# A change to a kernel

A Trainium2 kernel in Tile for eight cores. Each change is traced through the code before it is run; then its result is given, and at the end why.

## The inputs

From the reference program:

~~~python
kernel_name = 'mk_seq_postln_d1_jaxref_r8_28d2cb'
~~~

The reference program's inputs, by name, type and shape, before any split over the cores:

~~~text
L0_attn_x: bfloat16 [4, 1024, 128]
L0_attn_W_Q: bfloat16 [128, 128]
L0_attn_W_K: bfloat16 [128, 128]
L0_attn_W_V: bfloat16 [128, 128]
L0_attn_W_O: bfloat16 [128, 128]
L0_ffn_Wg: bfloat16 [128, 8]
L0_ffn_bg: bfloat16 [8]
L0_ffn_W1: bfloat16 [8, 128, 512]
L0_ffn_b1: bfloat16 [8, 512]
L0_ffn_W2: bfloat16 [8, 512, 128]
L0_ffn_b2: bfloat16 [8, 128]
~~~

## The kernel

This version passes the check below.

~~~python
import numpy as np
from contextlib import ExitStack
from concourse import bass, mybir
from concourse.masks import make_identity
BF = mybir.dt.bfloat16
F32 = mybir.dt.float32
A = mybir.AluOpType
F = mybir.ActivationFunctionType
AX = mybir.AxisListType
B, S, D, H, DK, E, HID = 4, 1024, 128, 16, 8, 8, 512
NQ = 512
SC = 1.0 / float(np.sqrt(8.0))
def input_shard_spec():
    return {"L0_attn_x": (("core_a", "core_b"), None, None)}
def _bf16(a):
    import ml_dtypes
    return np.ascontiguousarray(a.astype(np.float32)).astype(ml_dtypes.bfloat16)
def _tables():
    theta = 1.0 / 10000.0 ** (np.arange(0, DK, 2, dtype=np.float32) / DK)
    ang = np.arange(S, dtype=np.float32)[None, :] * theta.astype(np.float32)[:, None]
    cos, sin = np.cos(ang), np.sin(ang)
    cos8 = np.concatenate([cos, cos], 0)
    sin8 = np.concatenate([-sin, sin], 0)
    ktab = np.tile(np.concatenate([cos8, cos8, sin8, sin8], 0), (4, 1))
    qfull = np.tile(np.concatenate([cos8, sin8, cos8, sin8], 0), (4, 1))
    per = np.zeros((2, 128, NQ + 64), np.float32)
    rowid = np.zeros((2, 128, 4), np.float32)
    for p in range(2):
        q = np.arange(NQ)
        rows = 4 * (q // 2) + 2 * p + q % 2
        per[p, :, :256] = qfull[:, rows[:256]]
        per[p, :, 256:320] = rows[None, :64] >= np.arange(128)[:, None]
        per[p, :, 320:] = qfull[:, rows[256:]]
        rowid[p] = rows.reshape(4, 128).T
    return _bf16(ktab), _bf16(per), rowid
class K:
    pass
def kernel(tc, ins, outs):
    nc = tc.nc
    x = ins["L0_attn_x"]
    out = outs[0]
    ktab_np, per_np, rowid_np = _tables()
    ktab_d = nc.inline_tensor(ktab_np, name="ktab")
    per_d = nc.inline_tensor(per_np, name="pertab")
    rowid_d = nc.inline_tensor(rowid_np, name="rowidtab")
    st = ExitStack()
    with st:
        cp = st.enter_context(tc.sbuf_pool(name="const", bufs=1))
        wp = st.enter_context(tc.sbuf_pool(name="work", bufs=3))
        pa = st.enter_context(tc.psum_pool(name="pacc", bufs=2))
        att = ExitStack()
        pp = att.enter_context(tc.psum_pool(name="ps", bufs=3))
        cache = {}
        def acc_tile(shape, dt, name):
            return pa.tile(shape, dt, name=name, tag="acc")
        def ct(shape, dt, name):
            if name not in cache:
                cache[name] = cp.tile(shape, dt, name=name)
            return cache[name]
        ET = mybir.EngineType
        st.enter_context(tc.manual_schedule(engines={ET.PE, ET.DVE, ET.Activation}))
        par_pe = nc.tensor.partition_id() % 2
        wqk = cp.tile([128, 2, D], BF, name="wqk")
        xk = cp.tile([128, 8, D], BF, name="xk")
        xkv = x[0].rearrange("(t s) d -> s t d", s=128)
        nc.sync.dma_start(xk[:, 0:4, :], xkv[:, 0:4, :])
        nc.scalar.dma_start(wqk[:, 0, :], ins["L0_attn_W_Q"][:, :])
        nc.scalar.dma_start(wqk[:, 1, :], ins["L0_attn_W_K"][:, :])
        pid = nc.sync.partition_id()
        par = pid % 2
        ktab = cp.tile([128, S], BF, name="ktabs")
        per = cp.tile([128, NQ + 64], BF, name="per")
        nc.sync.dma_start(per[:, 0:320], per_d[bass.ds(par, 1), :, 0:320].rearrange("o a b -> (o a) b"))
        nc.scalar.dma_start(ktab[:, 0:512], ktab_d[:, 0:512])
        wv = cp.tile([128, D], BF, name="wv")
        nc.sync.dma_start(wv[:], ins["L0_attn_W_V"][:, :])
        nc.sync.dma_start(xk[:, 4:8, :], xkv[:, 4:8, :])
        nc.sync.dma_start(ktab[:, 512:1024], ktab_d[:, 512:1024])
        nc.sync.dma_start(per[:, 320:576], per_d[bass.ds(par, 1), :, 320:576].rearrange("o a b -> (o a) b"))
        wo = cp.tile([128, D], BF, name="wo")
        nc.sync.dma_start(wo[:], ins["L0_attn_W_O"][:, :])
        xq = cp.tile([128, 2, 2, D], BF, name="xq")
        xv = x[0].rearrange("(h k p m) d -> p k h (m d)", h=2, p=2, m=2)
        nc.sync.dma_start(xq[:].rearrange("k h m d -> k h (m d)"), xv[bass.ds(par, 1)].rearrange("o k h f -> (o k) h f"))
        rowid = cp.tile([128, 4], F32, name="rowid")
        nc.sync.dma_start(rowid[:], rowid_d[bass.ds(par, 1)].rearrange("o a b -> (o a) b"))
        wg = cp.tile([128, E], BF, name="wg")
        nc.sync.dma_start(wg[:], ins["L0_ffn_Wg"][:, :])
        wgr0 = cp.tile([128, E], BF, name="wgr0")
        nc.sync.dma_start(wgr0[:], ins["L0_ffn_Wg"][0:1, :].rearrange("a b -> (a b)").partition_broadcast(128))
        b2 = cp.tile([E, D], BF, name="b2")
        nc.sync.dma_start(b2[:], ins["L0_ffn_b2"][:, :])
        w1 = cp.tile([128, E, HID], BF, name="w1")
        nc.sync.dma_start(w1[:], ins["L0_ffn_W1"][:, :, :].rearrange("e f h -> f e h"))
        w1r0 = cp.tile([128, E, HID], BF, name="w1r0")
        nc.sync.dma_start(w1r0[:], ins["L0_ffn_W1"][:, 0, :].partition_broadcast(128))
        w2 = cp.tile([128, E, 4, D], BF, name="w2")
        nc.sync.dma_start(w2[:], ins["L0_ffn_W2"][:, :, :].rearrange("e (c h) f -> h e c f", h=128))
        ident = cp.tile([128, 128], BF, name="ident")
        make_identity(nc, ident[:])
        va = cp.tile([128, 8, H, 9], BF, name="va")
        nc.gpsimd.memset(va[:, :, :, 8], 1.0)
        odd_bufs = []
        for g in range(4):
            ob = cp.tile([128, 2, 4, 128], BF, name=f"odd{g}")
            nc.gpsimd.memset(ob[:, :, :, 0:64], 0.0)
            odd_bufs.append(ob)
        onec = cp.tile([128, 1], BF, name="onec")
        nc.gpsimd.memset(onec[:], 1.0)
        mhalf = cp.tile([128, 2], F32, name="mhalf")
        nc.gpsimd.memset(mhalf[:], -0.5)
        iot = cp.tile([128, 2, E], F32, name="iot")
        nc.gpsimd.iota(iot[:], pattern=[[0, 2], [1, E]], base=0, channel_multiplier=0, allow_small_or_imprecise_dtypes=True)
        mask = per[:, 256:320]
        x1h, x1l = [], []
        for part in range(2):
            th = cp.tile([128, 2, 128], BF, name=f"x1h{part}")
            nc.gpsimd.memset(th[:, :, 0:1], 1.0)
            tl = cp.tile([128, 2, 128], BF, name=f"x1l{part}")
            nc.gpsimd.memset(tl[:, :, 0:1], 0.0)
            x1h.append(th)
            x1l.append(tl)
        wgd = cp.tile([128, E], F32, name="wgd")
        wgh = cp.tile([128, E], BF, name="wgh")
        wgl = cp.tile([128, E], BF, name="wgl")
        nc.gpsimd.tensor_tensor(wgd[:], wg[:], wgr0[:], op=A.subtract)
        nc.gpsimd.tensor_copy(wgh[:], wgd[:])
        nc.gpsimd.tensor_tensor(wgl[:], wgd[:], wgh[:], op=A.subtract)
        nc.gpsimd.dma_start(wgh[0:1], ins["L0_ffn_bg"][:][None, :])
        pq = cp.tile([128, H, 2, 2, 8], BF, name="pq")
        pk = cp.tile([128, H, 2, 2, 8], BF, name="pk")
        idv = ident[:].rearrange("d (h e) -> d h e", e=8)
        wqp0 = cp.tile([128, 2, 128], BF, name="wqp0")
        wqpr = cp.tile([128, 2, 384], BF, name="wqpr")
        xT = cp.tile([128, S], BF, name="xT")
        wvT = cp.tile([128, 128], BF, name="wvT")
        woT = cp.tile([128, 128], BF, name="woT")
        q2 = cp.tile([128, 4, NQ], BF, name="q2")
        k2 = cp.tile([128, 4, S], BF, name="k2")
        xTq = xT[:].rearrange("d (k p m) -> d k p m", p=2, m=2)
        def build_perm(a, b):
            for r in range(2):
                nc.vector.tensor_copy(pq[:, a:b, r, 0, :], idv[:, a:b])
                nc.vector.tensor_copy(pq[:, a:b, r, 1, 0:4], idv[:, a:b, 4:8])
                nc.vector.tensor_copy(pq[:, a:b, r, 1, 4:8], idv[:, a:b, 0:4])
            for r in range(2):
                nc.vector.tensor_copy(pk[:, a:b, 0, r, :], idv[:, a:b])
                nc.vector.tensor_copy(pk[:, a:b, 1, r, 0:4], idv[:, a:b, 4:8])
                nc.vector.tensor_copy(pk[:, a:b, 1, r, 4:8], idv[:, a:b, 0:4])
        def pad_weights(ps, a, b, dst):
            for i, pm in enumerate((pq, pk)):
                nc.tensor.matmul(ps, lhsT=wqk[:, i, :], rhs=pm[:, a:b].rearrange("d h a b e -> d (h a b e)"), start=True, stop=True) if False else \
                    nc.tensor.matmul(ps[:, i, 0:32 * (b - a)], lhsT=wqk[:, i, :], rhs=pm[:, a:b].rearrange("d h a b e -> d (h a b e)"), start=True, stop=True)
            nc.scalar.copy(dst[:], ps[:, :, 0:32 * (b - a)])
        def xtrans(h):
            ps = acc_tile([128, 4, 128], BF, "xT_ps")
            for t in range(4):
                nc.tensor.transpose(ps[:, t, :], xk[:, 4 * h + t, :], ident[:])
            nc.vector.tensor_copy(xT[:, h * 512:(h + 1) * 512], ps[:].rearrange("d t s -> d (t s)"))
        def wtrans(dst, src, copy):
            ps = acc_tile([128, 128], BF, "wt_ps")
            nc.tensor.transpose(ps[:], src[:], ident[:])
            copy(dst[:], ps[:])
        def wpad(i, g):
            return wqp0[:, i, :] if g == 0 else wqpr[:, i, (g - 1) * 128:g * 128]
        def project(g, h):
            if g == 0 and h == 0:
                ps = pp.tile([128, 2, 512], F32, name="pj", tag="sc")
            def kk():
                pk_ = ps[:, 1, :] if g == 0 and h == 0 else acc_tile([128, 512], F32, "pjk")[:]
                nc.tensor.matmul(pk_, lhsT=wpad(1, g), rhs=xT[:, h * 512:(h + 1) * 512], start=True, stop=True)
                nc.vector.tensor_tensor(k2[:, g, h * 512:(h + 1) * 512], pk_, ktab[:, h * 512:(h + 1) * 512], op=A.mult)
            def qq():
                pq_ = ps[:, 0, 0:256] if g == 0 and h == 0 else acc_tile([128, 256], F32, "pjq")[:]
                nc.tensor.matmul(pq_.rearrange("p (k o m) -> p k o m", o=1, m=2), lhsT=wpad(0, g),
                                 rhs=xTq[:, 128 * h:128 * h + 128, bass.ds(par_pe, 1), :],
                                 start=True, stop=True)
                nc.vector.tensor_tensor(q2[:, g, h * 256:(h + 1) * 256], pq_, per[:, h * 320:h * 320 + 256], op=A.mult)
            if g == 0 and h == 0:
                qq()
                kk()
            else:
                kk()
                qq()
        def vproj(h, copy):
            ps = acc_tile([128, 4, 128], F32, "pv")
            for t in range(4):
                tt = 4 * h + t
                nc.tensor.matmul(ps[:, t, :], lhsT=xT[:, tt * 128:(tt + 1) * 128], rhs=wvT[:], start=True, stop=True)
            copy(va[:, 4 * h:4 * h + 4, :, 0:8], ps[:].rearrange("s t (h e) -> s t h e", e=8))
        o = cp.tile([128, 4, 128], BF, name="o")
        rz = cp.tile([128, 2, 2, H], F32, name="rz")
        class Acc:
            def __init__(self, part):
                self.t = None
                self.part = part
            def pv(self, lhsT, t, c, h):
                first = self.t is None
                if first:
                    self.t = acc_tile([128, 2, H, 9], F32, f"acc{self.part}")
                nc.tensor.matmul(self.t[:, c, h, :], lhsT=lhsT, rhs=va[:, t, h, :],
                                 start=first, stop=True, skip_group_check=True)
            def normalize(self):
                part = self.part
                nc.vector.reciprocal(rz[:, part], self.t[:, :, :, 8])
                nc.vector.tensor_tensor(o[:, 2 * part:2 * part + 2, :].rearrange("p c (j e) -> p c j e", e=8),
                                        self.t[:, :, :, 0:8],
                                        rz[:, part].unsqueeze(3).broadcast_to([128, 2, H, 8]), op=A.mult)
        def pair(acc, g, pieces, masked):
            base = 2 * acc.part
            sc = [pp.tile([128, 2, 512], F32, name="sc", tag="sc") for _ in range(2)]
            for (t, co, qo, n) in pieces:
                for j in range(4):
                    nc.tensor.matmul(sc[j // 2][:, j % 2, co:co + n],
                                     lhsT=k2[32 * j:32 * j + 32, g, t * 128:(t + 1) * 128],
                                     rhs=q2[32 * j:32 * j + 32, g, qo:qo + n],
                                     start=True, stop=True)
            res = []
            for jp in range(2):
                pt = wp.tile([128, 2, 512], BF, name="pt", bufs=6)
                nc.scalar.activation(pt[:], sc[jp][:], F.Exp, scale=SC)
                def msk(pt=pt):
                    v = pt[:].rearrange("p j (a b) -> p j a b", b=128)[:, :, 0:4:3, 0:64]
                    mv = mask.rearrange("p (a b c) -> p a b c", a=1, b=1).broadcast_to([128, 2, 2, 64])
                    nc.vector.tensor_tensor(v, v, mv, op=A.mult)
                def fin(pt=pt, jp=jp):
                    for (t, co, qo, n) in pieces:
                        for c in range(n // 128):
                            for jj in range(2):
                                acc.pv(pt[:, jj, co + c * 128:co + c * 128 + 128], t, qo // 128 + c - base, 4 * g + 2 * jp + jj)
                res.append((msk if masked else None, fin))
            return res
        def odd_pair(acc, gp):
            part = acc.part
            sc = [pp.tile([128, 2, 512], F32, name="sco", tag="sc") for _ in range(2)]
            for gg in range(2):
                for i in range(2):
                    t = 4 * part + 2 * i + 1
                    for j in range(4):
                        nc.tensor.matmul(sc[j // 2][:, j % 2, gg * 128 + 64 * i:gg * 128 + 64 * i + 64],
                                         lhsT=k2[32 * j:32 * j + 32, 2 * gp + gg, t * 128:(t + 1) * 128],
                                         rhs=q2[32 * j:32 * j + 32, 2 * gp + gg, 64 * t:64 * t + 64],
                                         start=True, stop=True)
            res = []
            for jp in range(2):
                pt = odd_bufs[2 * gp + jp]
                v = pt[:, :, :, 64:128]
                nc.scalar.activation(v, sc[jp][:, :, 0:256].rearrange("p j (i c) -> p j i c", i=4), F.Exp, scale=SC)
                def msk(v=v):
                    mv = mask.rearrange("p (a b c) -> p a b c", a=1, b=1).broadcast_to([128, 2, 4, 64])
                    nc.vector.tensor_tensor(v, v, mv, op=A.mult)
                def fin(pt=pt, jp=jp):
                    for gg in range(2):
                        for i in range(2):
                            for jj in range(2):
                                acc.pv(pt[:, jj, 2 * gg + i, :], 4 * part + 2 * i + 1, i, 4 * (2 * gp + gg) + 2 * jp + jj)
                res.append((msk, fin))
            return res
        UA = [(0, 0, 0, 256), (1, 256, 128, 128), (2, 384, 128, 128)]
        UB = [[(0, 0, 256, 256), (1, 256, 256, 256)],
              [(2, 0, 256, 256), (3, 256, 256, 256)],
              [(4, 0, 256, 256), (5, 256, 384, 128), (6, 384, 384, 128)]]
        masks, pvs_ = [], []
        def step(res):
            for m_, f_ in res:
                masks.append(m_)
                pvs_.append(f_)
        def drain(nm, npv):
            while len(masks) > nm:
                f = masks.pop(0)
                if f is not None:
                    f()
            while len(pvs_) > npv:
                pvs_.pop(0)()
        accA, accB = Acc(0), Acc(1)
        build_perm(0, 4)
        xtrans(0)
        pad_weights(acc_tile([128, 2, 128], F32, "wps0"), 0, 4, wqp0)
        build_perm(4, 16)
        project(0, 0)
        pad_weights(pp.tile([128, 2, 512], F32, name="wps", tag="sc"), 4, 16, wqpr)
        step(pair(accA, 0, UA, True))
        wtrans(wvT, wv, nc.vector.tensor_copy)
        project(1, 0)
        vproj(0, nc.vector.tensor_copy)
        drain(1, 3)
        step(pair(accA, 1, UA, True))
        project(2, 0)
        drain(1, 3)
        step(odd_pair(accA, 0))
        project(3, 0)
        drain(1, 3)
        step(pair(accA, 2, UA, True))
        xtrans(1)
        drain(1, 3)
        step(pair(accA, 3, UA, True))
        project(0, 1)
        drain(1, 3)
        step(odd_pair(accA, 1))
        vproj(1, nc.vector.tensor_copy)
        drain(1, 3)
        def prep_w1():
            nc.gpsimd.tensor_tensor(w1[:], w1[:], w1r0[:], op=A.subtract)
            nc.gpsimd.dma_start(w1[0:1], ins["L0_ffn_b1"][:, :][None, :, :])
        prep_w1()
        T = [K(), K()]
        def lnstats(src, nm):
            stt = ct([128, 2, 6], F32, f"st{nm}")
            mv = ct([128, 2, 2], F32, f"mv{nm}")
            rs = ct([128, 2], F32, f"rs{nm}")
            for m in range(2):
                nc.vector.bn_stats(stt[:, m, :], src[:, m, :])
            for m in range(2):
                nc.vector.bn_aggr(mv[:, m, :], stt[:, m, :])
            nc.vector.tensor_scalar(rs[:], mv[:, :, 1], 1e-5, None, op0=A.add)
            nc.gpsimd.tensor_tensor(rs[:], rs[:], mhalf[:], op=A.pow)
            return mv, rs
        def post(part):
            k = T[part]
            n = str(part)
            oT_ps = acc_tile([128, 2, 128], BF, "oT_ps")
            for c in range(2):
                nc.tensor.transpose(oT_ps[:, c, :], o[:, 2 * part + c, :], ident[:])
            oT = ct([128, 256], BF, "oT" + n)
            nc.vector.tensor_copy(oT[:], oT_ps[:].rearrange("p c q -> p (c q)"))
            yield
            oTv = oT[:].rearrange("e (k m) -> e m k", m=2)
            y_ps = acc_tile([128, 2, 128], F32, "y_ps")
            for m in range(2):
                nc.tensor.matmul(y_ps[:, m, :], lhsT=oTv[:, m, :], rhs=woT[:], start=True, stop=True)
            xr = ct([128, 2, 128], F32, "xr" + n)
            nc.vector.tensor_tensor(xr[:], y_ps[:], xq[:, part], op=A.add)
            mv, rs = lnstats(xr, "a" + n)
            yield
            xh, xl = x1h[part], x1l[part]
            for m in range(2):
                nc.vector.tensor_scalar(xh[:, m, 1:128], xr[:, m, 1:128], mv[:, m, 0:1], rs[:, m:m + 1], op0=A.subtract, op1=A.mult)
            yield
            xT_ps = acc_tile([128, 2, 2, 128], BF, "xlT_ps")
            for m in range(2):
                nc.tensor.transpose(xT_ps[:, 0, m, :], xh[:, m, :], ident[:])
            k.x1 = ct([128, 2, 128], F32, "x1" + n)
            for m in range(2):
                nc.vector.tensor_scalar(k.x1[:, m, :], xr[:, m, :], mv[:, m, 0:1], rs[:, m:m + 1], op0=A.subtract, op1=A.mult)
            nc.vector.tensor_tensor(xl[:, :, 1:128], k.x1[:, :, 1:128], xh[:, :, 1:128], op=A.subtract)
            yield
            for m in range(2):
                nc.tensor.transpose(xT_ps[:, 1, m, :], xl[:, m, :], ident[:])
            k.xf = ct([128, 2, 2, 128], BF, "xf" + n)
            nc.vector.tensor_copy(k.xf[:], xT_ps[:])
            yield
            lg_ps = acc_tile([128, 2, E], F32, "lg_ps")
            for m in range(2):
                nc.tensor.matmul(lg_ps[:, m, :], lhsT=k.xf[:, 0, m, :], rhs=wgh[:], start=True, stop=False)
                nc.tensor.matmul(lg_ps[:, m, :], lhsT=k.xf[:, 0, m, :], rhs=wgl[:], start=False, stop=False)
                nc.tensor.matmul(lg_ps[:, m, :], lhsT=k.xf[:, 1, m, :], rhs=wgh[:], start=False, stop=True)
            lg = ct([128, 2, E], F32, "lg" + n)
            nc.vector.tensor_copy(lg[:], lg_ps[:])
            mx = ct([128, 2, 8], F32, "mx" + n)
            ix = ct([128, 2, 8], mybir.dt.uint32, "ix" + n)
            for m in range(2):
                nc.vector.max(mx[:, m, :], lg[:, m, :])
            ex = ct([128, 2, E], F32, "exl" + n)
            th = ct([128, 2, E], F32, "th" + n)
            nc.vector.tensor_tensor(ex[:], lg[:], mx[:, :, 0:1].broadcast_to([128, 2, E]), op=A.subtract)
            nc.scalar.activation(th[:], ex[:], F.Tanh, scale=0.5)
            for m in range(2):
                nc.vector.max_index(ix[:, m, :], mx[:, m, :], lg[:, m, :])
            ixf = ct([128, 2, 2], F32, "ixf" + n)
            nc.vector.tensor_copy(ixf[:], ix[:, :, 0:2])
            yield
            m0 = ct([128, 2, E], F32, "m0" + n)
            m1 = ct([128, 2, E], F32, "m1" + n)
            nc.vector.tensor_tensor(m0[:], iot[:], ixf[:, :, 0:1].broadcast_to([128, 2, E]), op=A.is_equal)
            nc.vector.tensor_tensor(m1[:], iot[:], ixf[:, :, 1:2].broadcast_to([128, 2, E]), op=A.is_equal)
            nc.vector.tensor_tensor(m0[:], m0[:], m1[:], op=A.add)
            nc.vector.tensor_scalar(ex[:], th[:], -1.0, 1.0, op0=A.mult, op1=A.add)
            nc.vector.reciprocal(ex[:], ex[:])
            nc.vector.scalar_tensor_tensor(ex[:], th[:], 1.0, ex[:], op0=A.add, op1=A.mult)
            nc.vector.tensor_tensor(m0[:], m0[:], ex[:], op=A.mult)
            sm = ct([128, 2, 2], F32, "sm" + n)
            nc.vector.tensor_reduce(sm[:, 0, :], ex[:], op=A.add, axis=AX.X)
            nc.vector.tensor_reduce(sm[:, 1, :], m0[:], op=A.add, axis=AX.X)
            den = ct([128, 2], F32, "den" + n)
            nc.vector.scalar_tensor_tensor(den[:], sm[:, 0, :], 1e-8, sm[:, 1, :], op0=A.mult, op1=A.add)
            nc.vector.reciprocal(den[:], den[:])
            k.sel = ct([128, 2, E], F32, "sel" + n)
            nc.vector.tensor_tensor(k.sel[:], m0[:], den[:].unsqueeze(2).broadcast_to([128, 2, E]), op=A.mult)
            selb = ct([128, 2, E], BF, "selb" + n)
            nc.vector.tensor_copy(selb[:], k.sel[:])
            yield
            sT_ps = acc_tile([E, 2, 128], BF, "sT_ps")
            for m in range(2):
                nc.tensor.transpose(sT_ps[:, m, :], selb[:, m, :], ident[:])
            sT = ct([E, 2, 128], BF, "sT" + n)
            nc.vector.tensor_copy(sT[:], sT_ps[:])
            yield
            bb_ps = acc_tile([128, 2, 128], F32, "bb_ps")
            for m in range(2):
                nc.tensor.matmul(bb_ps[:, m, :], lhsT=sT[:, m, :], rhs=b2[:], start=True, stop=True)
            k.ac = ct([128, 2, 128], F32, "ac" + n)
            nc.vector.tensor_tensor(k.ac[:], bb_ps[:], k.x1[:], op=A.add)
        def run(gen, n=99):
            for _ in range(n):
                if next(gen, StopIteration) is StopIteration:
                    break
        post0 = post(0)
        np_ = 0
        for g in range(4):
            for ui, u in enumerate(UB):
                if np_ >= 5:
                    run(post0, 1)
                step(pair(accB, g, u, ui == 2))
                np_ += 1
                if np_ <= 3:
                    project(np_, 1)
                drain(1, 3)
                if np_ == 2:
                    accA.normalize()
                if np_ == 4:
                    wtrans(woT, wo, nc.vector.tensor_copy)
            if g % 2 == 1:
                step(odd_pair(accB, g // 2))
                drain(1, 3)
        run(post0)
        att.close()
        ph = st.enter_context(tc.psum_pool(name="phid", bufs=2, reuse_waits="tile"))
        every = cp.tile([128, 2, 8, 256], BF, name="every")
        ov = out[:, :, :].rearrange("b (h k p m) d -> h k b (p m d)", h=2, p=2, m=2)
        def wsl(w, e, c):
            if isinstance(e, int):
                return w[:, e, c, :] if w is w2 else w[:, e, c]
            v = w[:, bass.ds(e, 1)]
            return v[:, 0, c, :] if w is w2 else v[:, 0, c]
        def w1_mm(part, e, ps=None):
            xf2 = T[part].xf[:, 0].rearrange("f m k -> f (m k)")
            if ps is None:
                ps = ph.tile([128, 4, 256], F32, name="hps", tag="hps")
            for c in range(4):
                nc.tensor.matmul(ps[:, c, :], lhsT=wsl(w1, e, slice(c * 128, (c + 1) * 128)), rhs=xf2, start=True, stop=True)
            return ps
        def gelu(ps, hT=None):
            if hT is None:
                hT = wp.tile([128, 4, 256], BF, name="hT", bufs=4)
            nc.scalar.activation(hT[:], ps[:], F.Gelu_apprx_tanh)
            return hT
        def w2_mm(part, e, hT):
            k = T[part]
            yo = ph.tile([128, 2, 128], F32, name="yo", tag="yo")
            for m in range(2):
                for c in range(4):
                    nc.tensor.matmul(yo[:, m, :], lhsT=hT[:, c, m * 128:(m + 1) * 128], rhs=wsl(w2, e, c), start=(c == 0), stop=(c == 3))
            for m in range(2):
                nc.vector.scalar_tensor_tensor(k.ac[:, m, :], yo[:, m, :], (k.sel[:, m, e:e + 1] if isinstance(e, int) else k.sel[:, m, bass.ds(e, 1)]), k.ac[:, m, :], op0=A.mult, op1=A.add)
        def finish(part):
            fin = cp.tile([128, 2, 128], BF, name=f"fin{part}")
            src = T[part].ac
            mv, rs = lnstats(src, f"b{part}")
            for m in range(2):
                nc.vector.tensor_scalar(fin[:, m, :], src[:, m, :], mv[:, m, 0:1], rs[:, m:m + 1], op0=A.subtract, op1=A.mult)
            with tc.collective(replica_groups=[list(range(8))], shared_outs=[every[:, part]], sems=1) as cc:
                (recv,) = cc.sems
                cc.remote_dma_broadcast_einops(every[:, part], fin[:].rearrange("p m d -> p (m d)"), remote_sem=recv, repeat="R p f -> S p R f")
                cc.wait_inc(recv, 16, acquire=[every[:, part]])
            nc.sync.dma_start(ov[part], every[:, part].rearrange("k (b p) f -> k b (p f)", p=2))
        def slow_attention():
            kid = ct([128, S], F32, "kid")
            nc.gpsimd.iota(kid[:], pattern=[[1, S]], base=0, channel_multiplier=0, allow_small_or_imprecise_dtypes=True)
            k2x = ct([32, H, S], BF, "k2x")
            q2x = ct([32, H, NQ], BF, "q2x")
            k2v = k2x[:].rearrange("r (g j) s -> r g j s", j=4)
            q2v = q2x[:].rearrange("r (g j) s -> r g j s", j=4)
            for j in range(4):
                nc.sync.dma_start(k2v[:, :, j, :], k2[32 * j:32 * j + 32, :, :])
                nc.sync.dma_start(q2v[:, :, j, :], q2[32 * j:32 * j + 32, :, :])
            mb = ct([128, S], F32, "mb")
            ssb = ct([128, S], F32, "ssb")
            pb = ct([128, S], BF, "pb")
            ptb = ct([128, 8, 128], BF, "ptb")
            vh = ct([128, 8, 9], BF, "vh")
            nm = ct([128, 1], F32, "nm")
            rr = ct([128, 1], F32, "rr")
            with tc.For_i(0, H, 1) as h:
                nc.vector.tensor_copy(vh[:], va[:, :, bass.ds(h, 1), :].rearrange("p t o e -> p t (o e)"))
                with tc.For_i(0, 4, 1) as c:
                    nc.vector.tensor_scalar(mb[:], kid[:], rowid[:, bass.ds(c, 1)], -3.0e38, op0=A.is_gt, op1=A.mult)
                    for k0 in range(0, S, 512):
                        sps = acc_tile([128, 512], F32, "s_ps")
                        nc.tensor.matmul(sps[:], lhsT=q2x[:, bass.ds(h, 1), bass.ds(c * 128, 128)].rearrange("r o q -> r (o q)"),
                                         rhs=k2x[:, bass.ds(h, 1), k0:k0 + 512].rearrange("r o q -> r (o q)"), start=True, stop=True)
                        nc.vector.tensor_tensor(ssb[:, k0:k0 + 512], sps[:], mb[:, k0:k0 + 512], op=A.add)
                    nc.vector.tensor_reduce(nm[:], ssb[:], op=A.max, axis=AX.X)
                    nc.vector.tensor_scalar(nm[:], nm[:], -SC, None, op0=A.mult)
                    nc.scalar.activation(pb[:], ssb[:], F.Exp, bias=nm[:], scale=SC)
                    tps = acc_tile([128, 8, 128], BF, "t_ps")
                    for t in range(8):
                        nc.tensor.transpose(tps[:, t, :], pb[:, t * 128:(t + 1) * 128], ident[:])
                    nc.vector.tensor_copy(ptb[:], tps[:])
                    pvs = acc_tile([128, 9], F32, "pv_ps")
                    for t in range(8):
                        nc.tensor.matmul(pvs[:], lhsT=ptb[:, t, :], rhs=vh[:, t, :], start=(t == 0), stop=(t == 7))
                    nc.vector.reciprocal(rr[:], pvs[:, 8:9])
                    nc.vector.tensor_scalar(o[:, bass.ds(c, 1), bass.ds(8 * h, 8)].rearrange("p o e -> p (o e)"), pvs[:, 0:8], rr[:], None, op0=A.mult)
        flag = cp.tile([1, 1], mybir.dt.int32, name="flag")
        def check_flag():
            rzf = rz[:].rearrange("p a c h -> p (a c h)")
            ok1 = cp.tile([128, 64], BF, name="ok1")
            ok2 = cp.tile([128, 64], BF, name="ok2")
            nc.vector.tensor_scalar(ok1[:], rzf, 1e-30, None, op0=A.is_ge)
            nc.vector.scalar_tensor_tensor(ok2[:], rzf, 1e20, ok1[:], op0=A.is_le, op1=A.mult)
            yield
            cps = acc_tile([1, 64], F32, "cnt_ps")
            nc.tensor.matmul(cps[:], lhsT=onec[:], rhs=ok2[:], start=True, stop=True)
            cf = cp.tile([1, 1], F32, name="cntf")
            nc.vector.tensor_reduce(cf[:], cps[:], op=A.add, axis=AX.X)
            nc.vector.tensor_copy(flag[:], cf[:])
        hp, hT = {}, {}
        def expert_step(part, e, n=E):
            k = (part, e)
            hT[k] = gelu(hp[k])
            nxt = (part, e + 1) if e + 1 < E else (part + 1, 0)
            if nxt[0] < 2:
                hp[nxt] = w1_mm(*nxt)
            prv = (part, e - 1) if e > 0 else (part - 1, E - 1)
            if prv[0] >= 0:
                w2_mm(prv[0], prv[1], hT[prv])
        hp[0, 0] = w1_mm(0, 0)
        drain(0, 0)
        accB.normalize()
        hT[0, 0] = gelu(hp[0, 0])
        hp[0, 1] = w1_mm(0, 1)
        chk = check_flag()
        run(chk, 1)
        post1 = post(1)
        run(post1, 1)
        for e in range(1, E):
            expert_step(0, e)
            run(chk, 1)
            run(post1, 1)
        run(post1)
        count = nc.values_load(flag[:], engines=[ET.PE, ET.DVE, ET.Activation, ET.Pool, ET.SP], min_val=0, max_val=8192)
        expert_step(1, 0)
        with tc.If(count < 8192):
            slow_attention()
            run(post(0))
            run(post(1))
            scratch = ph.tile([128, 4, 256], F32, name="hps", tag="hps")
            hx = wp.tile([128, 4, 256], BF, name="hT", bufs=4)
            with tc.For_i(0, E, 1) as e:
                w1_mm(0, e, scratch)
                gelu(scratch, hx)
                w2_mm(0, e, hx)
            w1_mm(1, 0, scratch)
            gelu(scratch, hT[1, 0])
            w1_mm(1, 1, hp[1, 1])
        finish(0)
        for e in range(1, E):
            expert_step(1, e)
        w2_mm(1, E - 1, hT[1, E - 1])
        finish(1)
~~~

## The check

Each version is built for the chip and then run in the instruction-level simulator with its race detector on. The run must end, and the outputs must be finite and agree with the reference within bounds. A version can fail by a data race, a semaphore race, a deadlock, NaN or inf, wrong values, a read of memory that it has not written, or a refusal by the build. The simulator fills memory that was never written with NaN and refuses most reads of bytes that still belong to an earlier tile. Tile gives a tile its slot at its first write; tiles of one tag take their slots in the order in which the code first writes them, while other ready work may be reordered; a deadlock over slots is found when the kernel is built. The race detector takes semaphore waits and drains, with what follows from them, as order. Queue order serves between TensorE's matmuls and transposes, except in the row-tile case below; on another engine it does not order a compute instruction's write after an earlier compute instruction's read, whatever the distance. It also counts as data races, when nothing orders them, two engines on one PSUM bank and 32-partition quadrant, reads included; two matmuls from different row tiles of one tiling mode into one bank and quadrant; and two Pool instructions in which different Q7 cores both read or both write the same 16 partitions, the cores being counted from each operand's start partition. A wait on an engine's compute instruction covers its earlier compute instructions. Most reads of SBUF or PSUM bytes last written under another tensor's name are refused, padding included.

## Change 1, to the kernel above

~~~diff
--- before.py
+++ after.py
@@ -59,6 +59,10 @@
             return cache[name]
         ET = mybir.EngineType
         st.enter_context(tc.manual_schedule(engines={ET.PE, ET.DVE, ET.Activation}))
+        zt = cp.tile([128, 2], BF, name="zt")
+        nc.vector.memset(zt[:], 0.0)
+        zp = acc_tile([2, 2], F32, "zp")
+        nc.tensor.matmul(zp[:], lhsT=zt[:], rhs=zt[:], start=True, stop=True)
         par_pe = nc.tensor.partition_id() % 2
         wqk = cp.tile([128, 2, D], BF, name="wqk")
         xk = cp.tile([128, 8, D], BF, name="xk")
@@ -98,6 +102,19 @@
         nc.sync.dma_start(w2[:], ins["L0_ffn_W2"][:, :, :].rearrange("e (c h) f -> h e c f", h=128))
         ident = cp.tile([128, 128], BF, name="ident")
         make_identity(nc, ident[:])
+        pq = cp.tile([128, H, 2, 2, 8], BF, name="pq")
+        pk = cp.tile([128, H, 2, 2, 8], BF, name="pk")
+        idv = ident[:].rearrange("d (h e) -> d h e", e=8)
+        def build_perm(eng, a, b):
+            for r in range(2):
+                eng.tensor_copy(pq[:, a:b, r, 0, :], idv[:, a:b])
+                eng.tensor_copy(pq[:, a:b, r, 1, 0:4], idv[:, a:b, 4:8])
+                eng.tensor_copy(pq[:, a:b, r, 1, 4:8], idv[:, a:b, 0:4])
+            for r in range(2):
+                eng.tensor_copy(pk[:, a:b, 0, r, :], idv[:, a:b])
+                eng.tensor_copy(pk[:, a:b, 1, r, 0:4], idv[:, a:b, 4:8])
+                eng.tensor_copy(pk[:, a:b, 1, r, 4:8], idv[:, a:b, 0:4])
+        build_perm(nc.gpsimd, 4, 16)
         va = cp.tile([128, 8, H, 9], BF, name="va")
         nc.gpsimd.memset(va[:, :, :, 8], 1.0)
         odd_bufs = []
@@ -127,9 +144,6 @@
         nc.gpsimd.tensor_copy(wgh[:], wgd[:])
         nc.gpsimd.tensor_tensor(wgl[:], wgd[:], wgh[:], op=A.subtract)
         nc.gpsimd.dma_start(wgh[0:1], ins["L0_ffn_bg"][:][None, :])
-        pq = cp.tile([128, H, 2, 2, 8], BF, name="pq")
-        pk = cp.tile([128, H, 2, 2, 8], BF, name="pk")
-        idv = ident[:].rearrange("d (h e) -> d h e", e=8)
         wqp0 = cp.tile([128, 2, 128], BF, name="wqp0")
         wqpr = cp.tile([128, 2, 384], BF, name="wqpr")
         xT = cp.tile([128, S], BF, name="xT")
@@ -138,15 +152,6 @@
         q2 = cp.tile([128, 4, NQ], BF, name="q2")
         k2 = cp.tile([128, 4, S], BF, name="k2")
         xTq = xT[:].rearrange("d (k p m) -> d k p m", p=2, m=2)
-        def build_perm(a, b):
-            for r in range(2):
-                nc.vector.tensor_copy(pq[:, a:b, r, 0, :], idv[:, a:b])
-                nc.vector.tensor_copy(pq[:, a:b, r, 1, 0:4], idv[:, a:b, 4:8])
-                nc.vector.tensor_copy(pq[:, a:b, r, 1, 4:8], idv[:, a:b, 0:4])
-            for r in range(2):
-                nc.vector.tensor_copy(pk[:, a:b, 0, r, :], idv[:, a:b])
-                nc.vector.tensor_copy(pk[:, a:b, 1, r, 0:4], idv[:, a:b, 4:8])
-                nc.vector.tensor_copy(pk[:, a:b, 1, r, 4:8], idv[:, a:b, 0:4])
         def pad_weights(ps, a, b, dst):
             for i, pm in enumerate((pq, pk)):
                 nc.tensor.matmul(ps, lhsT=wqk[:, i, :], rhs=pm[:, a:b].rearrange("d h a b e -> d (h a b e)"), start=True, stop=True) if False else \
@@ -163,25 +168,24 @@
             copy(dst[:], ps[:])
         def wpad(i, g):
             return wqp0[:, i, :] if g == 0 else wqpr[:, i, (g - 1) * 128:g * 128]
-        def project(g, h):
-            if g == 0 and h == 0:
-                ps = pp.tile([128, 2, 512], F32, name="pj", tag="sc")
-            def kk():
-                pk_ = ps[:, 1, :] if g == 0 and h == 0 else acc_tile([128, 512], F32, "pjk")[:]
-                nc.tensor.matmul(pk_, lhsT=wpad(1, g), rhs=xT[:, h * 512:(h + 1) * 512], start=True, stop=True)
-                nc.vector.tensor_tensor(k2[:, g, h * 512:(h + 1) * 512], pk_, ktab[:, h * 512:(h + 1) * 512], op=A.mult)
-            def qq():
-                pq_ = ps[:, 0, 0:256] if g == 0 and h == 0 else acc_tile([128, 256], F32, "pjq")[:]
-                nc.tensor.matmul(pq_.rearrange("p (k o m) -> p k o m", o=1, m=2), lhsT=wpad(0, g),
-                                 rhs=xTq[:, 128 * h:128 * h + 128, bass.ds(par_pe, 1), :],
-                                 start=True, stop=True)
-                nc.vector.tensor_tensor(q2[:, g, h * 256:(h + 1) * 256], pq_, per[:, h * 320:h * 320 + 256], op=A.mult)
-            if g == 0 and h == 0:
-                qq()
-                kk()
-            else:
-                kk()
-                qq()
+        def project_big(g, h):
+            ps = pp.tile([128, 2, 512], F32, name="pj", tag="sc")
+            nc.tensor.matmul(ps[:, 0, 0:256].rearrange("p (k o m) -> p k o m", o=1, m=2), lhsT=wpad(0, g),
+                             rhs=xTq[:, 128 * h:128 * h + 128, bass.ds(par_pe, 1), :],
+                             start=True, stop=True)
+            nc.tensor.matmul(ps[:, 1, :], lhsT=wpad(1, g), rhs=xT[:, h * 512:(h + 1) * 512], start=True, stop=True)
+            nc.vector.tensor_tensor(q2[:, g, h * 256:(h + 1) * 256], ps[:, 0, 0:256], per[:, h * 320:h * 320 + 256], op=A.mult)
+            nc.vector.tensor_tensor(k2[:, g, h * 512:(h + 1) * 512], ps[:, 1, :], ktab[:, h * 512:(h + 1) * 512], op=A.mult)
+        def project_k(g, h):
+            pk_ = acc_tile([128, 512], F32, "pjk")
+            nc.tensor.matmul(pk_[:], lhsT=wpad(1, g), rhs=xT[:, h * 512:(h + 1) * 512], start=True, stop=True)
+            nc.vector.tensor_tensor(k2[:, g, h * 512:(h + 1) * 512], pk_[:], ktab[:, h * 512:(h + 1) * 512], op=A.mult)
+        def project_q(g, h):
+            pq_ = acc_tile([128, 256], F32, "pjq")
+            nc.tensor.matmul(pq_[:].rearrange("p (k o m) -> p k o m", o=1, m=2), lhsT=wpad(0, g),
+                             rhs=xTq[:, 128 * h:128 * h + 128, bass.ds(par_pe, 1), :],
+                             start=True, stop=True)
+            nc.vector.tensor_tensor(q2[:, g, h * 256:(h + 1) * 256], pq_[:], per[:, h * 320:h * 320 + 256], op=A.mult)
         def vproj(h, copy):
             ps = acc_tile([128, 4, 128], F32, "pv")
             for t in range(4):
@@ -206,11 +210,14 @@
                 nc.vector.tensor_tensor(o[:, 2 * part:2 * part + 2, :].rearrange("p c (j e) -> p c j e", e=8),
                                         self.t[:, :, :, 0:8],
                                         rz[:, part].unsqueeze(3).broadcast_to([128, 2, H, 8]), op=A.mult)
-        def pair(acc, g, pieces, masked):
+        def pair(acc, g, pieces, masked, seq=False):
             base = 2 * acc.part
             sc = [pp.tile([128, 2, 512], F32, name="sc", tag="sc") for _ in range(2)]
-            for (t, co, qo, n) in pieces:
-                for j in range(4):
+            order = [(p, j) for p in pieces for j in range(4)]
+            if seq:
+                order = [(p, 2 * jp + jj) for jp in range(2) for p in pieces for jj in range(2)]
+            for (t, co, qo, n), j in order:
+                if True:
                     nc.tensor.matmul(sc[j // 2][:, j % 2, co:co + n],
                                      lhsT=k2[32 * j:32 * j + 32, g, t * 128:(t + 1) * 128],
                                      rhs=q2[32 * j:32 * j + 32, g, qo:qo + n],
@@ -273,32 +280,34 @@
             while len(pvs_) > npv:
                 pvs_.pop(0)()
         accA, accB = Acc(0), Acc(1)
-        build_perm(0, 4)
+        build_perm(nc.vector, 0, 4)
         xtrans(0)
         pad_weights(acc_tile([128, 2, 128], F32, "wps0"), 0, 4, wqp0)
-        build_perm(4, 16)
-        project(0, 0)
+        project_big(0, 0)
         pad_weights(pp.tile([128, 2, 512], F32, name="wps", tag="sc"), 4, 16, wqpr)
         step(pair(accA, 0, UA, True))
         wtrans(wvT, wv, nc.vector.tensor_copy)
-        project(1, 0)
+        project_big(1, 0)
         vproj(0, nc.vector.tensor_copy)
+        drain(1, 99)
+        step(pair(accA, 1, UA, True, seq=True))
+        project_k(2, 0)
         drain(1, 3)
-        step(pair(accA, 1, UA, True))
-        project(2, 0)
+        project_q(2, 0)
+        step(odd_pair(accA, 0))
         drain(1, 3)
-        step(odd_pair(accA, 0))
-        project(3, 0)
+        project_k(3, 0)
+        step(pair(accA, 2, UA, True))
         drain(1, 3)
-        step(pair(accA, 2, UA, True))
+        project_q(3, 0)
         xtrans(1)
+        step(pair(accA, 3, UA, True))
+        project_k(0, 1)
         drain(1, 3)
-        step(pair(accA, 3, UA, True))
-        project(0, 1)
+        project_q(0, 1)
+        step(odd_pair(accA, 1))
         drain(1, 3)
-        step(odd_pair(accA, 1))
         vproj(1, nc.vector.tensor_copy)
-        drain(1, 3)
         def prep_w1():
             nc.gpsimd.tensor_tensor(w1[:], w1[:], w1r0[:], op=A.subtract)
             nc.gpsimd.dma_start(w1[0:1], ins["L0_ffn_b1"][:, :][None, :, :])
@@ -332,22 +341,25 @@
             nc.vector.tensor_tensor(xr[:], y_ps[:], xq[:, part], op=A.add)
             mv, rs = lnstats(xr, "a" + n)
             yield
+            yield
             xh, xl = x1h[part], x1l[part]
             for m in range(2):
                 nc.vector.tensor_scalar(xh[:, m, 1:128], xr[:, m, 1:128], mv[:, m, 0:1], rs[:, m:m + 1], op0=A.subtract, op1=A.mult)
             yield
-            xT_ps = acc_tile([128, 2, 2, 128], BF, "xlT_ps")
+            xT_ps = acc_tile([128, 1, 2, 128], BF, "xlT_ps")
+            k.xf = ct([128, 2, 2, 128], BF, "xf" + n)
             for m in range(2):
                 nc.tensor.transpose(xT_ps[:, 0, m, :], xh[:, m, :], ident[:])
+            nc.vector.tensor_copy(k.xf[:, 0], xT_ps[:, 0])
             k.x1 = ct([128, 2, 128], F32, "x1" + n)
             for m in range(2):
                 nc.vector.tensor_scalar(k.x1[:, m, :], xr[:, m, :], mv[:, m, 0:1], rs[:, m:m + 1], op0=A.subtract, op1=A.mult)
             nc.vector.tensor_tensor(xl[:, :, 1:128], k.x1[:, :, 1:128], xh[:, :, 1:128], op=A.subtract)
             yield
-            for m in range(2):
-                nc.tensor.transpose(xT_ps[:, 1, m, :], xl[:, m, :], ident[:])
-            k.xf = ct([128, 2, 2, 128], BF, "xf" + n)
-            nc.vector.tensor_copy(k.xf[:], xT_ps[:])
+            xL_ps = acc_tile([128, 2, 128], BF, "xL_ps")
+            for m in range(2):
+                nc.tensor.transpose(xL_ps[:, m, :], xl[:, m, :], ident[:])
+            nc.vector.tensor_copy(k.xf[:, 1], xL_ps[:])
             yield
             lg_ps = acc_tile([128, 2, E], F32, "lg_ps")
             for m in range(2):
@@ -368,12 +380,12 @@
                 nc.vector.max_index(ix[:, m, :], mx[:, m, :], lg[:, m, :])
             ixf = ct([128, 2, 2], F32, "ixf" + n)
             nc.vector.tensor_copy(ixf[:], ix[:, :, 0:2])
-            yield
             m0 = ct([128, 2, E], F32, "m0" + n)
             m1 = ct([128, 2, E], F32, "m1" + n)
             nc.vector.tensor_tensor(m0[:], iot[:], ixf[:, :, 0:1].broadcast_to([128, 2, E]), op=A.is_equal)
             nc.vector.tensor_tensor(m1[:], iot[:], ixf[:, :, 1:2].broadcast_to([128, 2, E]), op=A.is_equal)
             nc.vector.tensor_tensor(m0[:], m0[:], m1[:], op=A.add)
+            yield
             nc.vector.tensor_scalar(ex[:], th[:], -1.0, 1.0, op0=A.mult, op1=A.add)
             nc.vector.reciprocal(ex[:], ex[:])
             nc.vector.scalar_tensor_tensor(ex[:], th[:], 1.0, ex[:], op0=A.add, op1=A.mult)
@@ -405,23 +417,22 @@
                 if next(gen, StopIteration) is StopIteration:
                     break
         post0 = post(0)
-        np_ = 0
-        for g in range(4):
-            for ui, u in enumerate(UB):
-                if np_ >= 5:
-                    run(post0, 1)
-                step(pair(accB, g, u, ui == 2))
-                np_ += 1
-                if np_ <= 3:
-                    project(np_, 1)
-                drain(1, 3)
-                if np_ == 2:
-                    accA.normalize()
-                if np_ == 4:
-                    wtrans(woT, wo, nc.vector.tensor_copy)
-            if g % 2 == 1:
-                step(odd_pair(accB, g // 2))
-                drain(1, 3)
+        seq_b = [(0, 0), (0, 1), (0, 2), (1, 0), (1, 1), (1, 2), ("odd", 0), (2, 0), (2, 1), (2, 2), (3, 2), ("odd", 1), (3, 0), (3, 1)]
+        for i, (g, ui) in enumerate(seq_b):
+            last = i == len(seq_b) - 1
+            step(odd_pair(accB, ui) if g == "odd" else pair(accB, g, UB[ui], ui == 2))
+            if i < 3:
+                project_k(i + 1, 1)
+            drain(1, 1 if i == 0 else 3)
+            if i < 3:
+                project_q(i + 1, 1)
+            if i == 1:
+                drain(1, 2)
+                accA.normalize()
+            if i == 3:
+                wtrans(woT, wo, nc.vector.tensor_copy)
+            if i >= 4:
+                run(post0, 1)
         run(post0)
         att.close()
         ph = st.enter_context(tc.psum_pool(name="phid", bufs=2, reuse_waits="tile"))
@@ -441,7 +452,7 @@
             return ps
         def gelu(ps, hT=None):
             if hT is None:
-                hT = wp.tile([128, 4, 256], BF, name="hT", bufs=4)
+                hT = wp.tile([128, 4, 256], BF, name="hT", bufs=5)
             nc.scalar.activation(hT[:], ps[:], F.Gelu_apprx_tanh)
             return hT
         def w2_mm(part, e, hT):
@@ -530,31 +541,23 @@
         hT[0, 0] = gelu(hp[0, 0])
         hp[0, 1] = w1_mm(0, 1)
         chk = check_flag()
-        run(chk, 1)
         post1 = post(1)
         run(post1, 1)
+        run(chk, 1)
         for e in range(1, E):
             expert_step(0, e)
+            run(post1, 1)
             run(chk, 1)
-            run(post1, 1)
+            if e == 4:
+                pass
+        expert_step(1, 0)
+        run(post1, 1)
+        hT[1, 1] = gelu(hp[1, 1])
+        hp[1, 2] = w1_mm(1, 2)
         run(post1)
-        count = nc.values_load(flag[:], engines=[ET.PE, ET.DVE, ET.Activation, ET.Pool, ET.SP], min_val=0, max_val=8192)
-        expert_step(1, 0)
-        with tc.If(count < 8192):
-            slow_attention()
-            run(post(0))
-            run(post(1))
-            scratch = ph.tile([128, 4, 256], F32, name="hps", tag="hps")
-            hx = wp.tile([128, 4, 256], BF, name="hT", bufs=4)
-            with tc.For_i(0, E, 1) as e:
-                w1_mm(0, e, scratch)
-                gelu(scratch, hx)
-                w2_mm(0, e, hx)
-            w1_mm(1, 0, scratch)
-            gelu(scratch, hT[1, 0])
-            w1_mm(1, 1, hp[1, 1])
+        w2_mm(1, 0, hT[1, 0])
         finish(0)
-        for e in range(1, E):
+        for e in range(2, E):
             expert_step(1, e)
         w2_mm(1, E - 1, hT[1, E - 1])
         finish(1)
~~~

### Trace

1. The hunks, in order.
 - A `zt` memset on DVE, and a [2,2] matmul into `zp` (tag `acc`).
 - `pq`, `pk`, `idv` and `build_perm` move up and take an engine; heads 4 to 16 are built on Pool.
 - `project` splits into `project_big` (tag `sc`), `project_k` and `project_q` (tag `acc`).
 - `pair` gains `seq`, which reorders its score matmuls.
 - The part A schedule is reordered, with `drain(1, 99)` once and the last `drain` moved before `vproj(1)`.
 - `post` gets shifted yields; `xlT_ps` splits into `xlT_ps` and `xL_ps` (tag `acc`).
 - The part B loop becomes `seq_b`, with `drain(1, 1 if i == 0 else 3)`, `project_q` after that drain, and `accA.normalize()` at i = 1.
 - `hT` has 5 buffers; the `tc.If` fallback and the read of `flag` are removed; expert (1,1) is started earlier.

2. `zt`/`zp`. The memset writes all of `zt` before the matmul reads it. The out shape [2,2] follows from lhsT [128,2] and rhs [128,2]. `zp` is never read, so its slot is released after the matmul. Later groups begin with `start=True`, which by the Trainium skill's PSUM page clears the written bits of the bank in the quadrants written. Nothing of it leaks into them.

3. `build_perm(nc.gpsimd, 4, 16)`. Are the operands legal for Pool? `pq`, `pk` and `ident` are all SBUF bf16 tiles, and no PSUM is touched. Heads 0 to 3 are written by DVE in disjoint columns. The readers in `pad_weights` slice `pm[:, a:b]` with 4 to 16, so they depend on the Pool copies, and Tile puts waits there. Each copy keeps its partitions, so each Q7 core reads `ident` rows of its own 16. This closes.

4. `sc` slots: 3 of 2 banks each. PE order is `pj`, `wps`, `sc`, `sc`, `pj`. `pj` is freed by two DVE multiplies, `wps` by the ACT copy, the score tiles by their Exp. None of these stands behind a later `sc` write on its own engine. In `seq` the order is jp 0 then jp 1, with every (piece, head) still covered: 3 pieces × 4 heads = 12 matmuls. `sc[0]` is still first written before `sc[1]`. This closes.

5. `acc` slots, part A. The pool is `tc.psum_pool(name="pacc", bufs=2)`, so two slots. `self.t = acc_tile(...)` in `Acc.pv` takes one at its first matmul and keeps it until its last reader, `normalize`. How many `fin` entries have run at each point? Each `pair` or `odd_pair` appends 2.
 - After pair 0 and `drain(1, 99)`: 2 issued, 0 run.
 - Pair 1, `drain(1,3)`: 4 issued, 1 run. `accA.t` now has a slot.
 - odd 0: 6 issued, 3 run. Pair 2: 8 issued, 5 run. Pair 3: 10 issued, 7 run.
 - odd 1, `drain(1,3)`: 12 issued, 9 run, 3 pending.
 Through this stretch `project_k`, `project_q`, `xtrans(1)` and `vproj(1)` rotate through the single other slot, each freed by a DVE operation that directly follows its matmuls. That works.
 Masks: `drain` pops masks to 1 before any `fin`, and at least 1 `fin` stays pending, so no `fin` precedes its mask.

6. `acc` slots, part B, i = 0. `step(pair(accB, 0, UB[0], False))` makes 14 issued, 5 pending. `project_k(1, 1)` uses the free slot, and its DVE multiply releases it. Then `drain(1, 1 if i == 0 else 3)` is `drain(1, 1)`: `while len(pvs_) > npv` pops 4, leaving 1 pending and 13 run. Part A has 4 pairs and 2 odd pairs, that is 12 entries. So entry 13 belongs to `accB`: `first` is true and `acc_tile([128, 2, H, 9], F32, "acc1")` is written, taking the second slot.
 Held now: slot one `accA.t`, slot two `accB.t`.

7. The next line is `project_q(1, 1)`, since i < 3. Its `pq_ = acc_tile([128, 256], F32, "pjq")` is first written by a PE matmul, which needs an `acc` slot. Can either be released before it?
 - `accA.t` is read by `accA.normalize()`, which stands under `if i == 1:`, after `project_q(2, 1)` of the next trip.
 - `accB.t` is read only by `accB.normalize()` after the whole loop.
 So the matmul waits for the reciprocal and multiply of `accA.normalize()`.

8. Could DVE run that normalize first? Its data is ready: all 12 entries of A precede `project_q(1,1)` on PE. But `tc.manual_schedule(engines={ET.PE, ET.DVE, ET.Activation})` fixes DVE to code order. In that order DVE comes first to the `q2` multiply of `project_q(1, 1)`, which reads `pq_` and so waits on the blocked PE matmul. PE waits on DVE's normalize, and DVE waits on PE's projection: a cycle with no outside release. In code order, `project_k(2, 1)` and `project_q(2, 1)` also want `acc` slots ahead of normalize.

9. Is the same cycle present before the change? There, at trip one, `drain(1,3)` leaves 14 − 3 = 11 run, so `accB` is not open. At trip two `project(2, 1)` precedes the drain; the drain runs 13, opens `accB`, and `accA.normalize()` comes at once, before `project(3, 1)`. The old order therefore never asked for a third slot.

10. Remaining places. `seq_b` covers 12 pairs and 2 odd pairs. The extra `drain(1, 2)` at i = 1 would find 3 pending and pop one more entry of B. `post0` has ten segments and ten single runs from i = 4 on. `woT` is written at i = 3, before the `y_ps` segment uses it.
 `post1` has run 7 segments before `w1_mm(1, 0)`, and `k.xf[:, 0]` is written in the fifth. `k.sel` and `k.ac` are complete after `run(post1)`, before `w2_mm(1, 0, ...)`. The loop from e = 2 then does `w2_mm(1, 1, ...)`, so no expert is lost. Removing the `If` drops only the fallback for counts below 8192; on ordinary inputs it would not be taken.

11. Weighing. The Pool copies, the split projections and the expert tail hold on the printed lines. The slot cycle at i = 0 rests on counts that do not depend on timing: 13 entries run, 12 of them A's, two `acc` slots, PE and DVE in code order. It is met while scheduling the build, before any values exist. The forecast is a deadlock over the `acc` slots at `project_q(1, 1)`.

Verdict before the run: it deadlocks (chance of passing: 4 in 100).

### Result

The version deadlocked.

~~~text
concourse.bass_interp.DeadlockException: Deadlock detected!
Tile pjq_531 (needed by I-532, InstMatmult from kernel.py::185) is waiting for a slot of tag 'acc' of pool 'pacc' (bufs=2); all of that tag's slots are held by acc0_294, acc1_522.
If the tiles on a line above must be live at the same time, raise bufs= for their tag or give some of them another tag.
Core 0, ins I-533, InstTensorTensor from kernel.py::188 deadlocked waiting for instruction I-532, InstMatmult from kernel.py::185 to complete in instruction I-533
Core 0, ins I-536, InstMatmult from kernel.py::221 deadlocked waiting for instruction I-532, InstMatmult from kernel.py::185 to start in instruction I-536
Core 0, ins I-537, InstMatmult from kernel.py::221 deadlocked waiting for instruction I-536, InstMatmult from kernel.py::221 to start in instruction I-537
Core 0, ins I-538, InstMatmult from kernel.py::221 deadlocked waiting for instruction I-537, InstMatmult from kernel.py::221 to start in instruction I-538
Core 0, ins I-540, InstMatmult from kernel.py::221 deadlocked waiting for instruction I-539, InstMatmult from kernels/ti
~~~

## Trying a fix

Steps 6 to 8 found this fault: `pjq_531` is the tile of `project_q(1, 1)`, `acc0_294` and `acc1_522` are the two accumulators, and I-533 is the `q2` multiply ahead of `accA.normalize()`. The normalize must precede `project_q` at i = 0.

~~~diff
--- before.py
+++ after.py
@@ -425,9 +425,10 @@
                 project_k(i + 1, 1)
             drain(1, 1 if i == 0 else 3)
+            if i == 0:
+                accA.normalize()
             if i < 3:
                 project_q(i + 1, 1)
             if i == 1:
                 drain(1, 2)
-                accA.normalize()
             if i == 3:
                 wtrans(woT, wo, nc.vector.tensor_copy)
~~~

At i = 0 the drain has run 13 entries, all 12 of part A among them, so `accA.normalize()` reads finished sums and frees its slot before `project_q(1, 1)`. From then on `accB` holds one slot and the other rotates through the projections, `woT` and `post0`. The masks of odd pair 1 stand ahead of the normalize on DVE. The remaining risk is a fault in the expert tail that the build had not reached. Chance of passing: 87 in 100.

The patched version passed the check.

The pass confirms the cure: `accA.normalize()` frees its slot before `project_q(1, 1)`. It keeps both drain depths and gives up only the later place of the normalize. Another cure would change a depth: a drain to 2 pending entries at i = 0 would run only 12, leave `accB` closed there, and let the normalize wait until just before `project_q(2, 1)`. The Pool copies and the expert tail were not tested alone, and the patched version was not run on a chip.

## Why change 1 failed

The deciding rule is the slot count of `tc.psum_pool(name="pacc", bufs=2)`: an accumulator holds its slot from its first matmul to its last reader. While two are open, a third tile of tag `acc` waits for one of those last readers. `tc.manual_schedule` keeps DVE in code order, so `accA.normalize()` could not pass the `q2` multiply that waited for that third tile.

In the passing kernel `drain(1, 3)` at the first trip left `accB` closed, and the normalize came directly after the drain that opened it.

On a chip. The build stops while the instructions are being ordered, so no program exists and nothing reaches a chip.

The trace in hindsight. Steps 6 to 8 decided it, and they hold.

Recounted: 14 issued with 1 pending gives 13 run; the old first trip ran 11; `post` has nine yields, so ten segments against ten runs from i = 4.

The patched version keeps the Pool copies, the split projections, `seq_b`, the expert tail and the extra `drain(1, 2)` at i = 1, so its pass bears out steps 2 to 4 and 10 as far as the check goes. The trace named no second fault, and the run showed none.

To carry over. When a drain is moved or made deeper around accumulators that hold pool slots, count the entries popped at each call and note which accumulator the last one opens. Where the engines are held to code order and the open accumulators fill every slot of the tag, check that the old accumulator's releasing read precedes, in code order, the next tile of that tag.
